# A small Pool instruction ahead of each row-sum DMA on the gpsimd queue

A Trainium2 kernel in raw Bass, reviewed for correctness before it was run.

## The reference

~~~python
import numpy as np
import jax
import jax.numpy as jnp
def _softmax(x, axis=-1):
    return jax.nn.softmax(x, axis=axis)
def _gelu(x):
    return jax.nn.gelu(x, approximate=True)
def _silu(x):
    return jax.nn.silu(x)
def _sigmoid(x):
    return jax.nn.sigmoid(x)
def _layernorm(x, axis=-1, eps=1e-5):
    m = jnp.mean(x, axis=axis, keepdims=True)
    v = jnp.var(x, axis=axis, keepdims=True)
    return (x - m) / jnp.sqrt(v + eps)
def _scatter_add(tgt, idx, src, axis=0):
    return tgt.at[idx].add(src)
def _segment_sum(src, seg, n):
    return jax.ops.segment_sum(src, seg, n)
kernel_name = 'mk_conv_seq_d1_conv_nchw128_1a1f66'
def setup_inputs(seed: int = 0):
    np.random.seed(seed)
    _w = jnp.asarray
    def _rec_inputs():
        import jax
        import jax.numpy as jnp
        _gk = jax.random.key(seed)
        x = -0.0003957 + 1 * jax.random.normal(jax.random.fold_in(_gk, 1), (32, 128, 56, 56), jnp.float32)
        return x
    x = _rec_inputs()
    def _L0_conv_setup():
        import jax, jax.numpy as jnp
        import numpy as np
        POOL_K = 8
        THRESH = 0.05
        EPS = 1e-05
        def _round_ste(x):
            return x + jax.lax.stop_gradient(jnp.round(x) - x)
        def _quant_act_uint(x, scale, bits):
            n = 2.0 ** bits - 1.0
            return jnp.clip(_round_ste(x / scale), 0.0, n) * scale
        def _quant_weight_per_oc(w, bits):
            n = 2.0 ** (bits - 1) - 1.0
            s = jnp.max(jnp.abs(w), axis=(1, 2, 3), keepdims=True) / n
            return jnp.clip(_round_ste(w / s), -n, n) * s
        def _conv(x, w):
            return jax.lax.conv_general_dilated(x, w, window_strides=(1, 1), padding=((1, 1), (1, 1)), dimension_numbers=('NCHW', 'OIHW', 'NCHW'))
        def _predictor_mask(x):
            B, C, H, W = x.shape
            pooled = x.reshape(B, C, H // POOL_K, POOL_K, W // POOL_K, POOL_K).mean(axis=(3, 5))
            m = pooled >= THRESH
            m = jnp.repeat(jnp.repeat(m, POOL_K, axis=2), POOL_K, axis=3)
            return jax.lax.stop_gradient(m)
        key = jax.random.key(seed)
        k1, k2, k3 = jax.random.split(key, 3)
        x = jax.random.normal(k1, (32, 128, 56, 56), jnp.float32)
        w_high = jax.random.normal(k2, (128, 128, 3, 3), jnp.float32) * 0.05
        w_low = jax.random.normal(k3, (128, 128, 3, 3), jnp.float32) * 0.05
        return {'x': x, 'w_high': w_high, 'w_low': w_low, 'act_scale_high': jnp.float32(0.02), 'act_scale_low': jnp.float32(0.04)}
    _L0_conv_all = _L0_conv_setup()
    _L0_conv_in = {k: v for k, v in _L0_conv_all.items() if k in ('w_high', 'w_low', 'act_scale_high', 'act_scale_low', )}
    del _L0_conv_all
    return {
        "x": x,
        "L0_conv_w_high": _L0_conv_in["w_high"],
        "L0_conv_w_low": _L0_conv_in["w_low"],
        "L0_conv_act_scale_high": _L0_conv_in["act_scale_high"],
        "L0_conv_act_scale_low": _L0_conv_in["act_scale_low"],
    }
def reference(x, L0_conv_w_high, L0_conv_w_low, L0_conv_act_scale_high, L0_conv_act_scale_low):
    import jax
    import jax.numpy as jnp
    def _L0_conv_ref(x, w_high, w_low, act_scale_high, act_scale_low):
        import jax, jax.numpy as jnp
        import numpy as np
        POOL_K = 8
        THRESH = 0.05
        EPS = 1e-05
        def _round_ste(x):
            return x + jax.lax.stop_gradient(jnp.round(x) - x)
        def _quant_act_uint(x, scale, bits):
            n = 2.0 ** bits - 1.0
            return jnp.clip(_round_ste(x / scale), 0.0, n) * scale
        def _quant_weight_per_oc(w, bits):
            n = 2.0 ** (bits - 1) - 1.0
            s = jnp.max(jnp.abs(w), axis=(1, 2, 3), keepdims=True) / n
            return jnp.clip(_round_ste(w / s), -n, n) * s
        def _conv(x, w):
            return jax.lax.conv_general_dilated(x, w, window_strides=(1, 1), padding=((1, 1), (1, 1)), dimension_numbers=('NCHW', 'OIHW', 'NCHW'))
        def _predictor_mask(x):
            B, C, H, W = x.shape
            pooled = x.reshape(B, C, H // POOL_K, POOL_K, W // POOL_K, POOL_K).mean(axis=(3, 5))
            m = pooled >= THRESH
            m = jnp.repeat(jnp.repeat(m, POOL_K, axis=2), POOL_K, axis=3)
            return jax.lax.stop_gradient(m)
        mask = _predictor_mask(x)
        x_high = jnp.where(mask, x, EPS)
        x_low = jnp.where(mask, EPS, x)
        y_high = _conv(_quant_act_uint(x_high, act_scale_high, 8), _quant_weight_per_oc(w_high, 8))
        y_low = _conv(_quant_act_uint(x_low, act_scale_low, 4), _quant_weight_per_oc(w_low, 4))
        return y_high + y_low
    def _gn(v, G=32, eps=1e-5):
        B_, C_, H_, W_ = v.shape
        g = v.reshape(B_, G, C_ // G, H_, W_)
        m = jnp.mean(g, axis=(2, 3, 4), keepdims=True)
        s = jnp.var(g, axis=(2, 3, 4), keepdims=True)
        return ((g - m) / jnp.sqrt(s + eps)).reshape(v.shape)
    def _ln_c(v, eps=1e-6):
        m = jnp.mean(v, axis=1, keepdims=True)
        s = jnp.var(v, axis=1, keepdims=True)
        return (v - m) / jnp.sqrt(s + eps)
    def _ln_t(v, eps=1e-5):
        m = jnp.mean(v, axis=-1, keepdims=True)
        s = jnp.var(v, axis=-1, keepdims=True)
        return (v - m) / jnp.sqrt(s + eps)
    def _to_tokens(v):
        B_, C_, H_, W_ = v.shape
        return v.reshape(B_, C_, H_ * W_).transpose(0, 2, 1)
    def _from_tokens(t, like):
        B_, C_, H_, W_ = like.shape
        return t.transpose(0, 2, 1).reshape(B_, C_, H_, W_)
    x = _L0_conv_ref(x, L0_conv_w_high, L0_conv_w_low, L0_conv_act_scale_high, L0_conv_act_scale_low)
    return x
_drawn_inputs = setup_inputs
def setup_inputs(seed=0):
    import zlib
    import numpy as np
    out = dict(_drawn_inputs(seed))
    spreads = {}
    factors = {}
    for name, (base, spread) in spreads.items():
        noise = np.random.default_rng([zlib.crc32(name.encode()), seed]).standard_normal(out[name].shape)
        drawn = base * np.exp(spread * noise) if base else spread * noise
        out[name] = jnp.asarray(drawn.astype(out[name].dtype))
    for name, factor in factors.items():
        out[name] = (out[name] * factor).astype(out[name].dtype)
    return out
~~~

## The kernel before

This version passed the check below.

~~~python
from contextlib import ExitStack
import concourse.bass as bass
from concourse import mybir
ALU = mybir.AluOpType
ACT = mybir.ActivationFunctionType
AX = mybir.AxisListType
F32 = mybir.dt.float32
F16 = mybir.dt.float16
I16 = mybir.dt.int16
POOL = 8
THRESH = 0.05
EPS = 1e-5
TAPS = 9
BITS = {"h": (8, 8), "l": (4, 4)}
def conv_program(nc, x, w_high, w_low, scales, y):
    B, C, H, W = x.shape
    OC = w_high.shape[0]
    P = 128
    assert C == P and OC == P and H == 56 and W == 56 and B % 2 == 0 and B >= 6
    BY, BX = H // POOL, W // POOL
    HW = H * W
    PITCH = W + 2
    ODD = (H // 2 + 1) * PITCH + 4
    PLANE = 2 * ODD
    PAIRS = H // 2
    BAND = ((0, 8), (8, 8), (16, 4), (20, 8))
    BANDS = len(BAND)
    N_MAX = 8 * W
    assert N_MAX <= 512 and sum(count for _, count in BAND) == PAIRS
    SUMS = PAIRS * PITCH + 2
    CUT = (0, 3, BY)
    PART = [(CUT[q], CUT[q + 1]) for q in range(2)]
    FAST = (3,)
    MATS = TAPS + 12
    G21, G01, GP, GM = TAPS, TAPS + 3, TAPS + 6, TAPS + 9
    FIRST_MATS = TAPS + 6
    BORDERS = 8
    TILES = 3
    xd = x.rearrange("b c h w -> b c (h w)")
    yd = y.rearrange("b c h w -> b c (h w)")
    with ExitStack() as ctx:
        def sb(name, shape, dt):
            return ctx.enter_context(nc.sbuf_tensor(name, shape, dt))
        def sem(name):
            return ctx.enter_context(nc.semaphore(name))
        psum = ctx.enter_context(nc.psum_tensor("psum", [P, 8, 512], F32))
        BANK = [{"A": 4 * s, "B": 4 * s + 1, "T": 4 * s + 2,
                 "M0": 4 * s, "M3": 4 * s + 1, "M1": 4 * s + 2, "M2": 4 * s + 3} for s in range(2)]
        xbuf = [sb(f"xbuf{p}", [P, HW], F32) for p in range(2)]
        ybuf = [sb(f"ybuf{p}", [P, HW], F32) for p in range(2)]
        rounded = {k: [sb(f"rounded_{k}{p}", [P, HW], I16) for p in range(2)] for k in "hl"}
        clipped = {k: sb(f"clipped_{k}", [P, HW], F16) for k in "hl"}
        plane = {k: [sb(f"plane_{k}{p}", [P, PLANE], F16) for p in range(2)] for k in "hl"}
        rowsum = {k: [sb(f"rowsum_{k}{p}", [P, SUMS], F16) for p in range(2)] for k in "hl"}
        outer = {k: {b: [sb(f"outer_{k}{b}{p}", [P, 2, BAND[b][1] * PITCH + 2], F16) for p in range(2)] for b in FAST} for k in "hl"}
        inner = {k: {b: [sb(f"inner_{k}{b}{p}", [P, BAND[b][1] * PITCH + 2], F16) for p in range(2)] for b in FAST}
                 for k in "hl"}
        pooled = sb("pooled", [P, BY * BX], F32)
        chosen = sb("chosen", [P, BY * BX], F16)
        mask = {k: [sb(f"mask_{k}{p}", [P, BY, W], F16) for p in range(2)] for k in "hl"}
        shared = [sb(f"shared{s}", [P, N_MAX], F32) for s in range(2)]
        upper = sb("upper", [P, N_MAX], F32)
        lower = sb("lower", [P, N_MAX], F32)
        outer_taps = {k: sb(f"outer_taps_{k}", [P, 3, C], F16) for k in "hl"}
        half_taps = {k: sb(f"half_taps_{k}", [P, 3, C], F16) for k in "hl"}
        neg_out_scale = sb("neg_out_scale", [P, 1], F32)
        wraw = {k: sb(f"wraw_{k}", [P, TAPS, C], F32) for k in "hl"}
        wint = {k: sb(f"wint_{k}", [P, TAPS, C], I16) for k in "hl"}
        wq = {k: sb(f"wq_{k}", [P, MATS, C], F16) for k in "hl"}
        wT = {k: sb(f"wT_{k}", [P, MATS, OC], F16) for k in "hl"}
        ident = sb("ident", [P, P], F16)
        zero = sb("zero", [P, 1], F16)
        warm = sb("warm", [P, 1], F16)
        act_scales_sb = sb("act_scales", [P, 2], F32)
        act_scale = {k: act_scales_sb[:, j:j + 1] for j, k in enumerate("lh")}
        inv_act = {k: sb(f"inv_act_{k}", [P, 1], F32) for k in "hl"}
        eps_int = {k: sb(f"eps_int_{k}", [P, 1], I16) for k in "hl"}
        q_eps = {k: sb(f"q_eps_{k}", [P, 1], F32) for k in "hl"}
        neg_q_eps = {k: sb(f"neg_q_eps_{k}", [P, 1], F32) for k in "hl"}
        w_max = {k: sb(f"w_max_{k}", [P, 1], F32) for k in "hl"}
        w_scale = {k: sb(f"w_scale_{k}", [P, 1], F32) for k in "hl"}
        w_inv = {k: sb(f"w_inv_{k}", [P, 1], F32) for k in "hl"}
        ones = sb("ones", [P, 1], F16)
        one = sb("one", [P, 1], F32)
        out_scale = {k: sb(f"out_scale_{k}", [P, 1], F32) for k in "hl"}
        inv_high = sb("inv_high", [P, 1], F32)
        ratio = sb("ratio", [P, 1], F32)
        eps_sum = {k: sb(f"eps_sum_{k}", [P, 1], F32) for k in "hl"}
        bias_part = {k: sb(f"bias_part_{k}", [P, 1], F32) for k in "hl"}
        bias = sb("bias", [P, 1], F32)
        s_scales = sem("scales_loaded")
        s_w = {k: sem(f"w_loaded_{k}") for k in "hl"}
        s_ident = sem("ident_ready")
        s_chain = {e: sem(f"setup_chain_{e}") for e in ("vector", "gpsimd")}
        s_w_inv = {k: sem(f"w_inv_ready_{k}") for k in "hl"}
        s_act = sem("act_scales_ready")
        s_border = [sem(f"borders_ready{p}") for p in range(2)]
        s_w_sum = {k: sem(f"w_sum_ready_{k}") for k in "hl"}
        s_eps_sum = {k: sem(f"eps_sum_ready_{k}") for k in "hl"}
        s_out_scales = sem("out_scales_ready")
        s_ratio = sem("ratio_ready")
        s_bias = sem("bias_ready")
        s_wq = {k: sem(f"wq_ready_{k}") for k in "hl"}
        s_wt = {k: sem(f"w_transposed_{k}") for k in "hl"}
        s_wT = {k: sem(f"wT_ready_{k}") for k in "hl"}
        s_x_start = sem("x_start_loaded")
        s_x = [sem(f"x_loaded{p}") for p in range(2)]
        s_pooled = sem("x_pooled")
        s_chosen = sem("blocks_chosen")
        s_mask = {k: sem(f"mask_ready_{k}") for k in "hl"}
        s_round = {k: sem(f"rounded_ready_{k}") for k in "hl"}
        s_clip = {k: sem(f"clipped_ready_{k}") for k in "hl"}
        s_plane = {k: sem(f"plane_ready_{k}") for k in "hl"}
        s_diff = {k: sem(f"differences_ready_{k}") for k in "hl"}
        s_upper = sem("upper_ready")
        s_lower = sem("lower_ready")
        s_neg = sem("neg_out_scale_ready")
        s_taps = {k: sem(f"tap_sums_ready_{k}") for k in "hl"}
        s_rowsum = {k: sem(f"rowsum_ready_{k}") for k in "hl"}
        s_rows_copied = {k: sem(f"row_sums_begun_{k}") for k in "hl"}
        s_rows_summed = {k: sem(f"row_sums_landed_{k}") for k in "hl"}
        s_low = sem("low_product")
        s_low_inner = sem("low_inner_products")
        s_scaled = sem("low_scaled")
        s_scaled_inner = sem("low_inner_scaled")
        s_high = sem("high_product")
        s_shared = sem("shared_ready")
        s_out = sem("y_rows_ready")
        s_stored = [sem(f"y_stored{p}") for p in range(2)]
        block = ctx.enter_context(nc.Block())
        def rows(flat, at, stride, count):
            return bass.AP(flat.tensor, flat.offset + at, [list(flat.ap[0]), [stride, count], [1, W]])
        PRODUCTS = {"T": ((None, 3),), "A": ((0, 0), (2, G21)), "B": ((1, G01), (3, 6)),
                    "M1": ((None, GP),), "M2": (("d1-d2", GM),), "M0": (("d0-d2", 0),), "M3": (("d1-d3", 6),)}
        def moving(k, p, band, row, dx):
            t0, count = BAND[band]
            if row == "d1-d2":
                return rows(inner[k][band][p][:, :], 1 + dx, PITCH, count)
            if row in ("d0-d2", "d1-d3"):
                return rows(outer[k][band][p][:, int(row == "d1-d3"), :], 1 + dx, PITCH, count)
            if row is None:
                return rows(rowsum[k][p][:, :], t0 * PITCH + 1 + dx, PITCH, count)
            return rows(plane[k][p][:, :], row % 2 * ODD + (t0 + row // 2) * PITCH + 1 + dx, PITCH, count)
        def columns(band):
            return BAND[band][1] * W
        def fast_index(n, band):
            return len(FAST) * (n - 1) + FAST.index(band)
        def prepared(n, q=1):
            return n + 1 + q
        def first_image(n):
            return isinstance(n, int) and n == 0
        def fast(n, band):
            return band in FAST and not first_image(n)
        def early(n):
            return isinstance(n, int) and n < 2
        def over_images(eng, body):
            body(0, 0, 2)
            body(0, 1, 2)
            with eng.Fori(1, B // 2 - 1) as i:
                body(i, 0, 2)
                body(i, 1, 2)
            body(B // 2 - 1, 0, 1)
            body(B // 2 - 1, 1, 0)
        TURN_BANKS = {"l": (3, 7, 3), "h": (4, 5, 3)}
        TURNS = ((0, 8), (8, FIRST_MATS), (FIRST_MATS, MATS))
        w_sum = {"l": psum[:, 3, 0:1], "h": psum[:, 7, 0:1]}
        def setup_link(eng, name):
            count = [0]
            def link(ins):
                count[0] += 1
                ins.then_inc(s_chain[name], 1)
                eng.wait_ge(s_chain[name], count[0])
            return link
        @block.sync
        def _(sp):
            cut = PART[0][1] * POOL * W
            sp.dma_start(act_scales_sb[:, :], scales).then_inc(s_scales, 16)
            sp.dma_start(wraw["l"][:, :, :], w_low).then_inc(s_w["l"], 16)
            sp.dma_start(xbuf[0][:, 0:cut], xd[0, :, 0:cut]).then_inc(s_x_start, 16)
            sp.dma_start(wraw["h"][:, :, :], w_high).then_inc(s_w["h"], 16)
            sp.dma_start(xbuf[0][:, cut:HW], xd[0, :, cut:HW]).then_inc(s_x[0], 16)
            sp.dma_start(xbuf[1][:, :], xd[1, :, :]).then_inc(s_x[1], 16)
            def value(n, v):
                return v if isinstance(n, int) else sp.snap(v)
            def load_after(i, p):
                n = 2 * i + p
                sp.wait_ge(s_pooled, value(n, prepared(n)))
                sp.wait_ge(s_round["l"], value(n, 2 * n + 2))
                sp.wait_ge(s_round["h"], value(n, 2 * n + 2))
                sp.dma_start(xbuf[p][:, :], xd[bass.ds(2 * i + p + 2, 1), :, :].rearrange("b c n -> (b c) n")
                             ).then_inc(s_x[p], 16)
            half = 2 * BAND[2][0] * W
            PARTS = ((0, half), (half, HW))
            def store(i, p, part):
                n = 2 * i + p
                a, b = PARTS[part]
                sp.wait_ge(s_out, 8 * n + 4 * part + 4)
                sp.dma_start(yd[bass.ds(n, 1), :, a:b].rearrange("b c n -> (b c) n"), ybuf[p][:, a:b]
                             ).then_inc(s_stored[p], 16)
            load_after(0, 0)
            load_after(0, 1)
            def step(i, p, load=True):
                store(i, p, 0)
                if load:
                    load_after(i + 1, p)
                store(i, p, 1)
            step(0, 0)
            step(0, 1)
            with sp.Fori(1, B // 2 - 2) as i:
                step(i, 0)
                step(i, 1)
            for i in range(B // 2 - 2, B // 2):
                step(i, 0, load=False)
                step(i, 1, load=False)
            sp.wait_ge(s_stored[0], 32 * (B // 2))
            sp.wait_ge(s_stored[1], 32 * (B // 2))
        @block.gpsimd
        def _(pool):
            nc.gpsimd.memset(zero[:, :], 0.0).then_inc(s_ident, 1)
            nc.gpsimd.memset(ones[:, :], 1.0).then_inc(s_ident, 1)
            nc.gpsimd.memset(one[:, :], 1.0).then_inc(s_ident, 1)
            nc.gpsimd.memset(ident[:, :], 0.0).then_inc(s_ident, 1)
            pool.wait_ge(s_ident, 4)
            nc.gpsimd.affine_select(out=ident[:, :], in_=ident[:, :], compare_op=ALU.not_equal, fill=1.0,
                                    base=0, pattern=[[-1, P]], channel_multiplier=1).then_inc(s_ident, 1)
            pool.wait_ge(s_act, 1)
            def borders(p):
                for k in "lh":
                    flat = plane[k][p][:, :]
                    last = H // 2 * PITCH
                    sides = bass.AP(flat.tensor, flat.offset + 2 * PITCH,
                                    [list(flat.ap[0]), [ODD - PITCH, 2], [PITCH, H // 2 - 1], [1, 2]])
                    for part in (flat[:, 0:PITCH + 2], sides, flat[:, last + PITCH:ODD + 2],
                                 flat[:, ODD + last:PLANE]):
                        shape = list(part.shape)
                        src = zero[:, :]
                        for _ in shape[2:]:
                            src = src.unsqueeze(2)
                        nc.gpsimd.tensor_scalar(part, src.to_broadcast(shape), neg_q_eps[k][:, 0:1], 1.0, ALU.add,
                                                ALU.mult).then_inc(s_border[p], 1)
            link = setup_link(pool, "gpsimd")
            borders(0)
            for k in "lh":
                pool.wait_ge(s_w_inv[k], 1)
                nc.gpsimd.tensor_tensor(out_scale[k][:, :], w_scale[k][:, :], act_scale[k], ALU.mult
                                        ).then_inc(s_out_scales, 1)
            borders(1)
            pool.wait_ge(s_out_scales, 2)
            for k in "lh":
                pool.wait_ge(s_eps_sum[k], 1)
                link(nc.gpsimd.tensor_tensor(bias_part[k][:, :], eps_sum[k][:, :], out_scale[k][:, :], ALU.mult))
            nc.gpsimd.tensor_tensor(bias[:, :], bias_part["h"][:, :], bias_part["l"][:, :], ALU.add
                                    ).then_inc(s_bias, 1)
            def begin_row_sums(k, n, p):
                if early(n):
                    pool.wait_ge(s_border[p], BORDERS)
                pool.wait_ge(s_plane[k], 2 * prepared(n))
                nc.gpsimd.dma_start(rowsum[k][p][:, :], plane[k][p][:, ODD:ODD + SUMS]).then_inc(s_rows_copied[k], 16)
            def add_row_sums(k, n, p):
                pool.wait_ge(s_rows_copied[k], 16 * n)
                nc.gpsimd.dma_start(rowsum[k][p][:, :], plane[k][p][:, PITCH:PITCH + SUMS], accum_op=ALU.add
                                    ).then_inc(s_rows_summed[k], 16)
            def body(i, p, ahead):
                n = 2 * i + p
                if ahead > 0:
                    begin_row_sums("l", n + 1, 1 - p)
                    begin_row_sums("h", n + 1, 1 - p)
                    add_row_sums("l", n + 1, 1 - p)
                    add_row_sums("h", n + 1, 1 - p)
            over_images(pool, body)
        @block.tensor
        def _(pe):
            pe.wait_ge(s_ident, 5)
            def turn_weights(k, m):
                t0, t1 = TURNS[m]
                bank = psum[:, TURN_BANKS[k][m], :].bitcast(F16)
                for t in range(t0, t1):
                    last = nc.tensor.transpose(bank[:, (t - t0) * OC:(t - t0 + 1) * OC], wq[k][:, t, :], ident[:, :])
                last.then_inc(s_wt[k], 1)
            def sum_weights(k):
                pe.wait_ge(s_wT[k], 2)
                for t in range(TAPS):
                    last = nc.tensor.matmul(w_sum[k], wT[k][:, t, :], ones[:, :], start=(t == 0), stop=(t == TAPS - 1))
                last.then_inc(s_w_sum[k], 1)
            def products(k, p, band, tile):
                out = psum[:, BANK[band % 2][tile], 0:columns(band)]
                parts = [(row, mat + dx, dx) for row, mat in PRODUCTS[tile] for dx in range(3)]
                for j, (row, mat, dx) in enumerate(parts):
                    last = nc.tensor.matmul(out, wT[k][:, mat, :], moving(k, p, band, row, dx),
                                            start=(k == "l" and j == 0), stop=(j == len(parts) - 1),
                                            skip_group_check=True)
                return last
            def wait_prepared(k, n, band):
                if first_image(n):
                    pe.wait_ge(s_rowsum[k], 1 if band == 0 else 2)
                elif band == 0:
                    pe.wait_ge(s_rows_summed[k], 16 * n)
            def low(n, p, band):
                g = BANDS * n + band
                new = not (first_image(n) and band < 2)
                wait_prepared("l", n, band)
                if new:
                    pe.wait_ge(s_shared, g - 1)
                if fast(n, band):
                    if early(n):
                        pe.wait_ge(s_wT["l"], 3)
                    pe.wait_ge(s_diff["l"], 2 * fast_index(n, band) + 2)
                    products("l", p, band, "M1")
                    products("l", p, band, "M2").then_inc(s_low_inner, 1)
                    pe.wait_ge(s_out, 2 * g - 3)
                    products("l", p, band, "M0")
                    pe.wait_ge(s_out, 2 * g - 2)
                    products("l", p, band, "M3").then_inc(s_low, 1)
                else:
                    products("l", p, band, "T")
                    if new:
                        pe.wait_ge(s_out, 2 * g - 3)
                    products("l", p, band, "A")
                    if new:
                        pe.wait_ge(s_out, 2 * g - 2)
                    products("l", p, band, "B").then_inc(s_low, 1)
            def high(n, p, band):
                g = BANDS * n + band
                wait_prepared("h", n, band)
                if fast(n, band):
                    if early(n):
                        pe.wait_ge(s_wT["h"], 3)
                    pe.wait_ge(s_diff["h"], 2 * fast_index(n, band) + 2)
                    pe.wait_ge(s_scaled_inner, fast_index(n, band) + 1)
                    products("h", p, band, "M1").then_inc(s_high, 1)
                    products("h", p, band, "M2")
                    pe.wait_ge(s_scaled, g + 1)
                    products("h", p, band, "M0").then_inc(s_high, 1)
                    products("h", p, band, "M3").then_inc(s_high, 1)
                else:
                    pe.wait_ge(s_scaled, g + 1)
                    for tile in "TAB":
                        products("h", p, band, tile).then_inc(s_high, 1)
            pe.wait_ge(s_wq["l"], 3)
            turn_weights("l", 0)
            turn_weights("l", 1)
            def body(i, p, _):
                n = 2 * i + p
                if early(n):
                    pe.wait_ge(s_border[p], BORDERS)
                for pair in range(BANDS // 2):
                    if first_image(n) and pair == 0:
                        pe.wait_ge(s_wT["l"], 2)
                        low(n, p, 0)
                        pe.wait_ge(s_wq["h"], 3)
                        turn_weights("h", 0)
                        turn_weights("h", 1)
                        sum_weights("l")
                        sum_weights("h")
                        high(n, p, 0)
                        low(n, p, 1)
                        high(n, p, 1)
                    else:
                        low(n, p, 2 * pair)
                        low(n, p, 2 * pair + 1)
                        high(n, p, 2 * pair)
                        high(n, p, 2 * pair + 1)
                    if first_image(n):
                        k = "lh"[pair]
                        pe.wait_ge(s_wq[k], 5)
                        if k == "l":
                            pe.wait_ge(s_eps_sum["l"], 1)
                        else:
                            pe.wait_ge(s_wT["l"], 3)
                        turn_weights(k, 2)
            over_images(pe, body)
        def elements(q):
            if q is None:
                return slice(0, HW)
            return slice(PART[q][0] * POOL * W, PART[q][1] * POOL * W)
        @block.scalar
        def _(act):
            def quantise(k, i, p, q):
                n = 2 * i + p
                if first_image(n):
                    part = elements(q)
                    if q == 0:
                        act.wait_ge(s_x_start, 16)
                    else:
                        act.wait_ge(s_x[p], 16)
                else:
                    part = slice(q * HW // 2, (q + 1) * HW // 2)
                    if q == 0:
                        act.wait_ge(s_x[p], 16 * i + 16)
                        if not early(n):
                            act.wait_ge(s_clip[k], prepared(n - 2))
                nc.scalar.activation(rounded[k][p][:, part], xbuf[p][:, part], ACT.Relu,
                                     scale=inv_act[k][:, 0:1]).then_inc(s_round[k], 1)
            def masks(n, p, q=None):
                a0, a1 = (0, BY) if q is None else PART[q]
                act.wait_ge(s_chosen, prepared(n, 1 if q is None else q))
                for k, sign, offset in (("l", -1.0, one[:, 0:1]), ("h", 1.0, 0.0)):
                    if not early(n):
                        act.wait_ge(s_plane[k], 2 * prepared(n - 2))
                    nc.scalar.activation(mask[k][p][:, a0:a1, :].rearrange("p a (b x) -> p (a b) x", x=POOL),
                                         chosen[:, a0 * BX:a1 * BX].unsqueeze(2).to_broadcast([P, (a1 - a0) * BX, POOL]),
                                         ACT.Identity, scale=sign, bias=offset).then_inc(s_mask[k], 1)
            def turned_weights(k, m):
                t0, t1 = TURNS[m]
                act.wait_ge(s_wt[k], m + 1)
                bank = psum[:, TURN_BANKS[k][m], :].bitcast(F16)
                nc.scalar.copy(wT[k][:, t0:t1, :], bank[:, 0:(t1 - t0) * OC].rearrange("p (t o) -> p t o", o=OC)
                               ).then_inc(s_wT[k], 1)
            act.wait_ge(s_ident, 4)
            nc.scalar.activation(warm[:, :], zero[:, :], ACT.Relu)
            act.wait_ge(s_act, 1)
            quantise("l", 0, 0, 0)
            quantise("h", 0, 0, 0)
            masks(0, 0, 0)
            for m in range(2):
                turned_weights("l", m)
            quantise("l", 0, 0, 1)
            quantise("h", 0, 0, 1)
            for m in range(2):
                turned_weights("h", m)
            def scale_banks(bank, count, band):
                banks = psum[:, bank:bank + count, 0:columns(band)]
                return nc.scalar.activation(banks, banks, ACT.Identity, scale=ratio[:, 0:1])
            def low_scaled(n, band):
                g = BANDS * n + band
                first = BANK[band % 2]["A"]
                if first_image(n) and band == 0:
                    act.wait_ge(s_ratio, 1)
                if fast(n, band):
                    act.wait_ge(s_low_inner, fast_index(n, band) + 1)
                    scale_banks(first + 2, 2, band).then_inc(s_scaled_inner, 1)
                    act.wait_ge(s_low, g + 1)
                    scale_banks(first, 2, band).then_inc(s_scaled, 1)
                else:
                    act.wait_ge(s_low, g + 1)
                    scale_banks(first, 3, band).then_inc(s_scaled, 1)
            def shared_tile(n, band):
                g = BANDS * n + band
                if first_image(n) and band == 0:
                    act.wait_ge(s_bias, 1)
                act.wait_ge(s_high, TILES * g + 1)
                nc.scalar.activation(shared[band % 2][:, 0:columns(band)], psum[:, BANK[band % 2]["T"], 0:columns(band)],
                                     ACT.Identity, bias=bias[:, 0:1], scale=out_scale["h"][:, 0:1]
                                     ).then_inc(s_shared, 1)
            def body(i, p, ahead):
                n = 2 * i + p
                if first_image(n):
                    low_scaled(n, 0)
                    for k in "lh":
                        act.wait_ge(s_w_sum[k], 1)
                        nc.scalar.activation(eps_sum[k][:, :], w_sum[k], ACT.Identity, scale=q_eps[k][:, 0:1]
                                             ).then_inc(s_eps_sum[k], 1)
                    masks(0, 0, 1)
                    shared_tile(n, 0)
                    quantise("l", 0, 1, 0)
                    quantise("l", 0, 1, 1)
                    low_scaled(n, 1)
                    quantise("h", 0, 1, 0)
                    shared_tile(n, 1)
                    quantise("h", 0, 1, 1)
                    turned_weights("l", 2)
                    masks(1, 1)
                    for q in range(2):
                        quantise("l", 1, 0, q)
                    low_scaled(n, 2)
                    low_scaled(n, 3)
                    shared_tile(n, 2)
                    shared_tile(n, 3)
                    for q in range(2):
                        quantise("h", 1, 0, q)
                    turned_weights("h", 2)
                    return
                if ahead > 0:
                    masks(n + 1, 1 - p)
                if ahead > 1:
                    quantise("l", i + 1, p, 0)
                low_scaled(n, 0)
                if ahead > 1:
                    quantise("l", i + 1, p, 1)
                low_scaled(n, 1)
                shared_tile(n, 0)
                if ahead > 1:
                    quantise("h", i + 1, p, 0)
                shared_tile(n, 1)
                if ahead > 1:
                    quantise("h", i + 1, p, 1)
                low_scaled(n, 2)
                low_scaled(n, 3)
                shared_tile(n, 2)
                shared_tile(n, 3)
            over_images(act, body)
        @block.vector
        def _(dve):
            link = setup_link(dve, "vector")
            def act_scales():
                dve.wait_ge(s_scales, 16)
                for k in "lh":
                    top = 2.0 ** BITS[k][0] - 1.0
                    link(nc.vector.reciprocal(inv_act[k][:, :], act_scale[k]))
                    link(nc.vector.tensor_scalar(eps_int[k][:, :], inv_act[k][:, :], EPS, 0.0, ALU.mult, ALU.max))
                    link(nc.vector.tensor_scalar(q_eps[k][:, :], eps_int[k][:, :], top, None, ALU.min))
                    last = nc.vector.tensor_scalar(neg_q_eps[k][:, :], q_eps[k][:, :], -1.0, None, ALU.mult)
                    if k == "l":
                        link(last)
                    else:
                        last.then_inc(s_act, 1)
            def weights(k):
                dve.wait_ge(s_w[k], 16)
                link(nc.vector.tensor_reduce(w_max[k][:, :], wraw[k][:, :, :].rearrange("p t c -> p (t c)"), AX.X,
                                             ALU.max, apply_absolute_value=True))
                link(nc.vector.tensor_scalar(w_scale[k][:, :], w_max[k][:, :], 1.0 / (2.0 ** (BITS[k][1] - 1) - 1.0),
                                             None, ALU.mult))
                nc.vector.reciprocal(w_inv[k][:, :], w_scale[k][:, :]).then_inc(s_w_inv[k], 1)
                dve.wait_ge(s_w_inv[k], 1)
                top = 2.0 ** (BITS[k][1] - 1) - 1.0
                link(nc.vector.tensor_scalar(wint[k][:, :, :], wraw[k][:, :, :], w_inv[k][:, 0:1], None, ALU.mult))
                nc.vector.tensor_scalar(wq[k][:, 0:TAPS, :], wint[k][:, :, :], top, -top,
                                        ALU.min, ALU.max).then_inc(s_wq[k], 1)
                dve.wait_ge(s_wq[k], 1)
                for at, of in ((G21, 6), (G01, 0)):
                    nc.vector.tensor_tensor(wq[k][:, at:at + 3, :], wq[k][:, of:of + 3, :], wq[k][:, 3:6, :],
                                            ALU.subtract).then_inc(s_wq[k], 1)
            def fast_weights(k):
                dve.wait_ge(s_wq[k], 1)
                nc.vector.tensor_tensor(outer_taps[k][:, :, :], wq[k][:, 0:3, :], wq[k][:, 6:9, :], ALU.add
                                        ).then_inc(s_taps[k], 1)
                nc.vector.tensor_scalar(half_taps[k][:, :, :], wq[k][:, 3:6, :], 0.5, None, ALU.mult
                                        ).then_inc(s_taps[k], 1)
                dve.wait_ge(s_taps[k], 2)
                for at, op in ((GP, ALU.add), (GM, ALU.subtract)):
                    nc.vector.scalar_tensor_tensor(wq[k][:, at:at + 3, :], outer_taps[k][:, :, :], 0.5,
                                                   half_taps[k][:, :, :], ALU.mult, op).then_inc(s_wq[k], 1)
            def low_ratio():
                dve.wait_ge(s_out_scales, 2)
                link(nc.vector.reciprocal(inv_high[:, :], out_scale["h"][:, :]))
                nc.vector.tensor_tensor(ratio[:, :], out_scale["l"][:, :], inv_high[:, :], ALU.mult
                                        ).then_inc(s_ratio, 1)
                nc.vector.tensor_scalar(neg_out_scale[:, :], out_scale["h"][:, :], -1.0, None, ALU.mult
                                        ).then_inc(s_neg, 1)
            def pool_blocks(i, p, q=None):
                n = 2 * i + p
                a0, a1 = (0, BY) if q is None else PART[q]
                if first_image(n) and q == 0:
                    dve.wait_ge(s_x_start, 16)
                else:
                    dve.wait_ge(s_x[p], 16 * i + 16)
                nc.vector.tensor_reduce(
                    pooled[:, a0 * BX:a1 * BX].rearrange("p (a b) -> p a b", b=BX),
                    xbuf[p][:, elements(q)].rearrange("p (a y b x) -> p a b y x", y=POOL, b=BX, x=POOL),
                    AX.XY, ALU.add).then_inc(s_pooled, 1)
            def choose(n, q=None):
                a0, a1 = (0, BY) if q is None else PART[q]
                dve.wait_ge(s_pooled, prepared(n, 1 if q is None else q))
                if not first_image(n):
                    for k in "hl":
                        dve.wait_ge(s_mask[k], prepared(n - 1))
                nc.vector.tensor_scalar(chosen[:, a0 * BX:a1 * BX], pooled[:, a0 * BX:a1 * BX], 1.0 / POOL ** 2, THRESH,
                                        ALU.mult, ALU.is_ge).then_inc(s_chosen, 1)
            def clip(k, n, p, q=None):
                dve.wait_ge(s_round[k], 2 * n + 2 if q is None else q + 1)
                nc.vector.tensor_scalar(clipped[k][:, elements(q)], rounded[k][p][:, elements(q)],
                                        2.0 ** BITS[k][0] - 1.0, q_eps[k][:, 0:1], ALU.min, ALU.subtract
                                        ).then_inc(s_clip[k], 1)
            def apply_mask(k, n, p, q=None):
                a0, a1 = (0, BY) if q is None else PART[q]
                dve.wait_ge(s_clip[k], prepared(n, 1 if q is None else q))
                dve.wait_ge(s_mask[k], prepared(n, 1 if q is None else q))
                if not early(n):
                    dve.wait_ge(s_high, TILES * BANDS * (n - 1))
                for y, at in ((0, ODD), (1, PITCH)):
                    nc.vector.tensor_tensor(
                        rows(plane[k][p][:, :], at + a0 * POOL // 2 * PITCH + 2, PITCH, (a1 - a0) * POOL // 2
                             ).rearrange("p (a y) w -> p a y w", y=POOL // 2),
                        clipped[k][:, elements(q)].rearrange("p (a y s w) -> p a y s w", y=POOL // 2, s=2, w=W
                                                             )[:, :, :, y, :],
                        mask[k][p][:, a0:a1, :].unsqueeze(2).to_broadcast([P, a1 - a0, POOL // 2, W]),
                        ALU.mult).then_inc(s_plane[k], 1)
            def row_sums(k, q):
                p = 0
                a0, a1 = PART[q]
                at, size = a0 * POOL // 2 * PITCH, (a1 - a0) * POOL // 2 * PITCH + 2
                dve.wait_ge(s_border[p], BORDERS)
                dve.wait_ge(s_plane[k], 2 * prepared(0, q))
                flat = plane[k][p][:, :]
                nc.vector.tensor_tensor(rowsum[k][p][:, at:at + size], flat[:, ODD + at:ODD + at + size],
                                        flat[:, PITCH + at:PITCH + at + size], ALU.add).then_inc(s_rowsum[k], 1)
            def differences(k, n, p, band):
                if early(n):
                    dve.wait_ge(s_border[p], BORDERS)
                dve.wait_ge(s_plane[k], 2 * prepared(n))
                flat = plane[k][p][:, :]
                t0, count = BAND[band]
                at, size = t0 * PITCH, count * PITCH + 2
                both = flat.rearrange("p (s n) -> p s n", s=2)
                nc.vector.tensor_tensor(outer[k][band][p][:, :, :], both[:, :, at:at + size],
                                        both[:, :, at + PITCH:at + PITCH + size], ALU.subtract).then_inc(s_diff[k], 1)
                nc.vector.tensor_tensor(inner[k][band][p][:, :], flat[:, ODD + at:ODD + at + size],
                                        flat[:, PITCH + at:PITCH + at + size], ALU.subtract).then_inc(s_diff[k], 1)
            def y_rows(p, band, e):
                t0, count = BAND[band]
                return rows(ybuf[p][:, :], (2 * t0 + e) * W, 2 * W, count)
            def tile(band, name):
                return psum[:, BANK[band % 2][name], 0:columns(band)]
            def by_rows(flat):
                return flat.rearrange("p (t w) -> p t w", w=W)
            def fast_rows(n, p, band):
                g = BANDS * n + band
                f = fast_index(n, band)
                dve.wait_ge(s_shared, g + 1)
                dve.wait_ge(s_high, TILES * g + 2)
                for to, scale, ready in ((upper, neg_out_scale, s_upper), (lower, out_scale["h"], s_lower)):
                    nc.vector.scalar_tensor_tensor(to[:, 0:columns(band)], tile(band, "M2"), scale[:, 0:1],
                                                   shared[band % 2][:, 0:columns(band)], ALU.mult, ALU.add
                                                   ).then_inc(ready, 1)
                for e, name, scale, part, ready in ((0, "M0", out_scale["h"], upper, s_upper),
                                                    (1, "M3", neg_out_scale, lower, s_lower)):
                    dve.wait_ge(s_high, TILES * g + 2 + e)
                    dve.wait_ge(ready, f + 1)
                    nc.vector.scalar_tensor_tensor(y_rows(p, band, e), by_rows(tile(band, name)), scale[:, 0:1],
                                                   by_rows(part[:, 0:columns(band)]), ALU.mult, ALU.add
                                                   ).then_inc(s_out, 1)
            def out_row(n, p, band, e):
                g = BANDS * n + band
                if e == 0:
                    dve.wait_ge(s_shared, g + 1)
                dve.wait_ge(s_high, TILES * g + 2 + e)
                nc.vector.scalar_tensor_tensor(y_rows(p, band, e), by_rows(tile(band, "AB"[e])), out_scale["h"][:, 0:1],
                                               by_rows(shared[band % 2][:, 0:columns(band)]), ALU.mult, ALU.add
                                               ).then_inc(s_out, 1)
            def out_rows(n, p, band):
                if fast(n, band):
                    fast_rows(n, p, band)
                else:
                    out_row(n, p, band, 0)
                    out_row(n, p, band, 1)
            act_scales()
            weights("l")
            pool_blocks(0, 0, 0)
            choose(0, 0)
            clip("l", 0, 0, 0)
            apply_mask("l", 0, 0, 0)
            row_sums("l", 0)
            weights("h")
            clip("h", 0, 0, 0)
            apply_mask("h", 0, 0, 0)
            row_sums("h", 0)
            low_ratio()
            pool_blocks(0, 0, 1)
            choose(0, 1)
            for k in "lh":
                clip(k, 0, 0, 1)
            for k in "lh":
                apply_mask(k, 0, 0, 1)
                row_sums(k, 1)
            def body(i, p, ahead):
                n = 2 * i + p
                m, mp = n + 1, 1 - p
                if first_image(n):
                    pool_blocks(0, 1)
                    out_rows(n, p, 0)
                    choose(1)
                    clip("l", m, mp)
                    clip("h", m, mp)
                    out_rows(n, p, 1)
                    for k in "lh":
                        fast_weights(k)
                    pool_blocks(1, 0)
                    choose(2)
                    apply_mask("l", m, mp)
                    out_rows(n, p, 2)
                    apply_mask("h", m, mp)
                    out_rows(n, p, 3)
                    for k in "lh":
                        differences(k, m, mp, 3)
                    return
                if ahead > 0:
                    clip("l", m, mp)
                    clip("h", m, mp)
                    apply_mask("l", m, mp)
                    apply_mask("h", m, mp)
                if not early(n):
                    dve.wait_ge(s_stored[p], 32 * i)
                out_rows(n, p, 0)
                out_row(n, p, 1, 0)
                if ahead > 0:
                    differences("l", m, mp, 3)
                out_row(n, p, 1, 1)
                if ahead > 0:
                    differences("h", m, mp, 3)
                if ahead > 1:
                    pool_blocks(i + 1, p)
                    choose(n + 2)
                out_rows(n, p, 2)
                out_rows(n, p, 3)
            over_images(dve, body)
def kernel(x, L0_conv_w_high, L0_conv_w_low, L0_conv_act_scale_high, L0_conv_act_scale_low):
    import numpy as np
    import concourse.bacc as bacc
    from concourse.bass_utils import run_bass_kernel_spmd
    nc = bacc.Bacc("TRN2", target_bir_lowering=False, num_devices=1)
    arrays, args = {}, []
    for name, a in (("x", x), ("w_high", L0_conv_w_high), ("w_low", L0_conv_w_low),
                    ("scales", np.tile(np.stack([L0_conv_act_scale_low, L0_conv_act_scale_high]), (128, 1)))):
        if a.ndim == 4 and name != "x":
            a = np.transpose(a, (0, 2, 3, 1)).reshape(a.shape[0], TAPS, a.shape[1])
        a = np.ascontiguousarray(a)
        arrays[name] = a
        args.append(nc.dram_tensor(name, a.shape, mybir.dt.from_np(a.dtype), kind="ExternalInput").ap())
    b, _, h, w = arrays["x"].shape
    y = nc.dram_tensor("y", (b, arrays["w_high"].shape[0], h, w), F32, kind="ExternalOutput").ap()
    conv_program(nc, *args, y)
    result = run_bass_kernel_spmd(nc, [arrays], core_ids=[0])
    return result.results[0]["y"]
~~~

## The change

Each of the four row-sum DMAs that the Pool engine starts per image now has a short Pool instruction between its semaphore wait and its `dma_start`. The helper `step()` adds the constant tile `one` to itself into a new [P, 1] scratch tile, `taken`, whose value nobody uses. The wait is then taken by an ordinary Pool instruction, and the DMA follows it in the Pool stream. The row sums, the convolution and every semaphore count stay as they were.

~~~diff
--- before.py
+++ after.py
@@ -81,8 +81,9 @@
         w_scale = {k: sb(f"w_scale_{k}", [P, 1], F32) for k in "hl"}
         w_inv = {k: sb(f"w_inv_{k}", [P, 1], F32) for k in "hl"}
         ones = sb("ones", [P, 1], F16)
         one = sb("one", [P, 1], F32)
+        taken = sb("taken", [P, 1], F32)
         out_scale = {k: sb(f"out_scale_{k}", [P, 1], F32) for k in "hl"}
         inv_high = sb("inv_high", [P, 1], F32)
         ratio = sb("ratio", [P, 1], F32)
         eps_sum = {k: sb(f"eps_sum_{k}", [P, 1], F32) for k in "hl"}
@@ -250,15 +251,19 @@
                 pool.wait_ge(s_eps_sum[k], 1)
                 link(nc.gpsimd.tensor_tensor(bias_part[k][:, :], eps_sum[k][:, :], out_scale[k][:, :], ALU.mult))
             nc.gpsimd.tensor_tensor(bias[:, :], bias_part["h"][:, :], bias_part["l"][:, :], ALU.add
                                     ).then_inc(s_bias, 1)
+            def step():
+                nc.gpsimd.tensor_tensor(taken[:, :], one[:, :], one[:, :], ALU.add)
             def begin_row_sums(k, n, p):
                 if early(n):
                     pool.wait_ge(s_border[p], BORDERS)
                 pool.wait_ge(s_plane[k], 2 * prepared(n))
+                step()
                 nc.gpsimd.dma_start(rowsum[k][p][:, :], plane[k][p][:, ODD:ODD + SUMS]).then_inc(s_rows_copied[k], 16)
             def add_row_sums(k, n, p):
                 pool.wait_ge(s_rows_copied[k], 16 * n)
+                step()
                 nc.gpsimd.dma_start(rowsum[k][p][:, :], plane[k][p][:, PITCH:PITCH + SUMS], accum_op=ALU.add
                                     ).then_inc(s_rows_summed[k], 16)
             def body(i, p, ahead):
                 n = 2 * i + p
~~~

## The check

The check is the build for the chip, then a run in the instruction-level simulator with its race detector on. The run must end, and the outputs must be finite and agree with the reference within bounds. The ways it can end:

A. it passes
B. a data race: two accesses to the same memory (SBUF, PSUM or DRAM) that nothing orders, a PSUM bank conflict among them
C. a semaphore race: a wait that different increments can meet, or an increment or clear that is not ordered with a wait and can change what the wait sees
D. deadlock or hang: instructions wait on each other for ever, whether the build finds the cycle, the simulator stops, or the run times out
E. NaN or inf turns up in an output or on the way
F. wrong values: finite, but they differ from the reference by more than the check allows
G. a read of memory that was never written or still holds another tile's data, or an access out of bounds
H. the build refuses the kernel: no space, an operand or instruction that the hardware rules do not allow, or a check of the builder such as low-precision accumulation
I. the chip stops the program with an error

## The review, before the run

The change adds one SBUF tile, `taken`, and one Pool instruction that runs before each of four DMAs per body. The DMA lines, the waits and all increments are unchanged, so the risk lies in the new instruction's operands and in whether the waits still gate the DMAs.

**Writes to `taken`.** The only writer is `nc.gpsimd.tensor_tensor(taken[:, :], one[:, :], one[:, :], ALU.add)`, and nobody reads the tile. `over_images` runs `body` with `ahead > 0` for n = 0..30, so there are 31 × 4 = 124 writes to the same four bytes per partition. The instruction has no `then_inc`, so it raises no semaphore itself to report that a write has landed.

Between consecutive writes, with n = 0:
- First "l", then "h". The only wait between them is `pool.wait_ge(s_plane["h"], 6)`, met by DVE masking. DVE does not depend on `step()`, so this wait says nothing about the first write.
- "h", then the first `add_row_sums`. The wait is `s_rows_copied["l"] >= 16`. That is the completion of a DMA issued after the first step, and the DMA neither reads `taken` nor waits for it.
- The two adds. The wait is `s_rows_copied["h"] >= 16`, with the same objection.

The successive writes are therefore write-after-write on one engine, ordered by program order alone.

Elsewhere the kernel does not rely on program order for SBUF hazards on one engine. `setup_link` waits after each chained operation. `ident` is filled, then `pool.wait_ge(s_ident, 4)` precedes the in-place `affine_select`. `pooled`, `clipped`, `upper` and `lower` are rewritten only after a semaphore path. The visible exception is matmul accumulation in PSUM, on another engine, so the passing version does not show that Pool program order is accepted.

The GPSIMD Engine Reference in the Trainium skill says completion gates only what waits on an instruction's semaphore and does not hold back the next Pool instruction. On the chip each core rewrites its own partitions with the same 2.0, so the value cannot suffer. A detector that counts an access as finished only through a semaphore would still report the pair. A detector that accepts in-order writes of one engine would pass it.

**Reads of `one`.** It is filled by `memset` with `s_ident`, and Pool waits for 4 before anything else. ScalarE only reads it as the bias in `masks`. Safe.

**Gating of the DMAs.** Each wait stays ahead of its DMA in the same Pool stream, with `step()` in between. The copy still follows `s_plane`, and the accumulate still follows `s_rows_copied`. Safe if the stream issues in order.

**Counts.** For image 1, `2 * prepared(1)` is 6. Image 0 gives 4 increments of `s_plane` and image 1 gives 2. `s_rows_copied` and `s_rows_summed` each gain 16 per image from image 1 on, matching `16 * n`. `step()` increments nothing, so no wait can be met early.

**Deadlock.** `step()` waits for nothing of its own and adds no edge. Safe.

**Space and build.** The large tiles come to about 188 KB per partition, below the roughly 208 KiB usable, and `taken` adds 4 bytes plus padding. An fp32 `tensor_tensor` on Pool is already used for `out_scale` and `bias`. There is no PSUM operand. Safe.

**Numerics and uninitialised reads.** The data path to `y` is untouched, and `taken` is never read. Safe.

**Port sharing.** Two SBUF inputs on Pool can contend with DVE, which costs time and not correctness.

The place that deserves the least trust is the repeated write of `taken`, first between `begin_row_sums("l", ...)` and `begin_row_sums("h", ...)`. No line of the code closes it.

Chances: A 0.40, B 0.53, C 0.01, D 0.02, E 0.005, F 0.01, G 0.005, H 0.015, I 0.005.

Forecast: B

## The result

The version failed with a data race.

~~~text
RaceCondition: Single-core race (core 0)
WRITE(taken) without proper synchronization with prior op WRITE(taken) which is Pool instruction #32, but this WRITE is only synchronized with Pool instructions through #31.
Prior Instruction I-222 :  PL TensorTensor wait:S[plane_ready_l]>=6 out=[dt.float32@taken_set:[[1, 128], [1, 1]]] in=[dt.float32@one_set:[[1, 128], [1, 1]], dt.float32@one_set:[[1, 128], [1, 1]]] op=AluOpType.add 
Current Instruction I-226 :  PL TensorTensor wait:S[plane_ready_h]>=6 out=[dt.float32@taken_set:[[1, 128], [1, 1]]] in=[dt.float32@one_set:[[1, 128], [1, 1]], dt.float32@one_set:[[1, 128], [1, 1]]] op=AluOpType.add 
~~~

## The repair

A later version passed the same check. Against the failing version:

~~~diff
--- before.py
+++ after.py
@@ -82,7 +82,6 @@
         w_inv = {k: sb(f"w_inv_{k}", [P, 1], F32) for k in "hl"}
         ones = sb("ones", [P, 1], F16)
         one = sb("one", [P, 1], F32)
-        taken = sb("taken", [P, 1], F32)
         out_scale = {k: sb(f"out_scale_{k}", [P, 1], F32) for k in "hl"}
         inv_high = sb("inv_high", [P, 1], F32)
         ratio = sb("ratio", [P, 1], F32)
@@ -252,17 +251,18 @@
                 link(nc.gpsimd.tensor_tensor(bias_part[k][:, :], eps_sum[k][:, :], out_scale[k][:, :], ALU.mult))
             nc.gpsimd.tensor_tensor(bias[:, :], bias_part["h"][:, :], bias_part["l"][:, :], ALU.add
                                     ).then_inc(s_bias, 1)
-            def step():
-                nc.gpsimd.tensor_tensor(taken[:, :], one[:, :], one[:, :], ALU.add)
+            def step(n):
+                if not isinstance(n, int):
+                    pool.snap(n)
             def begin_row_sums(k, n, p):
                 if early(n):
                     pool.wait_ge(s_border[p], BORDERS)
                 pool.wait_ge(s_plane[k], 2 * prepared(n))
-                step()
+                step(n)
                 nc.gpsimd.dma_start(rowsum[k][p][:, :], plane[k][p][:, ODD:ODD + SUMS]).then_inc(s_rows_copied[k], 16)
             def add_row_sums(k, n, p):
                 pool.wait_ge(s_rows_copied[k], 16 * n)
-                step()
+                step(n)
                 nc.gpsimd.dma_start(rowsum[k][p][:, :], plane[k][p][:, PITCH:PITCH + SUMS], accum_op=ALU.add
                                     ).then_inc(s_rows_summed[k], 16)
             def body(i, p, ahead):
~~~

## Which parts matter

Each of these was run through the same check:

- the repair without its part at lines 85 to 85 (from `taken = sb("taken", [P, 1], F32)`) of the failing version: passed the check

## Why

The fault is the body of the helper, `nc.gpsimd.tensor_tensor(taken[:, :], one[:, :], one[:, :], ALU.add)`. Every call writes the same [P, 1] tile, and no call carries a `then_inc`. No semaphore reports directly that one of these writes has finished, and after its setup Pool issues no other compute instruction that raises one.

The reported pair is the first two calls. In `body(0, 0, 2)`, n is 0 and `ahead > 0`, so Pool runs `begin_row_sums("l", 1, 1)` and then `begin_row_sums("h", 1, 1)`. The threshold is `2 * prepared(1)`, and `prepared(1)` is 1 + 1 + 1 = 3, so each waits for 6. These are the two waits that the tool prints, `S[plane_ready_l]>=6` on I-222 and `S[plane_ready_h]>=6` on I-226.

The events on Pool run as follows:
1. Pool waits on `s_plane["l"]` and issues the first write of `taken`.
2. It issues the "l" copy DMA.
3. It waits on `s_plane["h"]` and issues the second write of `taken`.

The wait in step 3 is met by DVE's `apply_mask`; the wait on `s_border[1]` just ahead of it is met by `borders(1)`, which Pool issued before the first write. DVE waits on nothing that the first write raises, since that write raises nothing. The second write is thus ordered after earlier Pool work only. The tool states this as "only synchronized with Pool instructions through #31", while the earlier write is "Pool instruction #32". Program order on one engine did not count as ordering for two writes to the same SBUF bytes.

The repair replaces the arithmetic with `pool.snap(n)`, and only where `n` is not a Python int. `snap` turns a register into a value, so `step(n)` has no SBUF output and the racing pair no longer exists. This cures the race and does not hide it, because the conflicting accesses are gone.

The parts of the repair weigh differently:
- Removing the `tensor_tensor` is what matters. The kernel before the change has no `step()` at all and passed the same check, so absence of the write is enough.
- The `snap` call and the `n` argument play no part in ordering `taken`. They take the place of the removed instruction inside the loop; the kernel before the change passed without them.
- Deleting `taken = sb("taken", [P, 1], F32)` has nothing to do with the fault. The repair without that part passed, so an unused tile is harmless.

Another way would be to keep the add, give it a `then_inc` on a semaphore of its own, and make Pool wait for the previous count before the next call. That was not run.

Three things are not settled. The tool reported one pair, so it is not shown whether it would also object to the later pairs, including those separated by a wait on `s_rows_copied`. Which instruction is #31 cannot be read from the message. Whether `snap` achieves what the dummy instruction was for is not shown either; the runs show only that the repaired version passes.

## On a chip

Harm on a chip looks unlikely: every write stores the same 1.0 + 1.0 in the same bytes, and nothing reads `taken`, so only the checker has cause to object. This rests on the code, and on the GPSIMD Engine Reference in the Trainium skill, which gives each Q7 core its own 16 partitions; no chip run is shown.

## The review in hindsight

The review was right, and it named the pair that the tool reported: the writes in `begin_row_sums("l", ...)` and `begin_row_sums("h", ...)`. The deciding step was to ask what each wait between two writes of `taken` proves, and to find that `s_plane["h"]` is raised by DVE, which never hears of the first write. The count of `2 * prepared(1)` as 6 matches the printed waits. The review called the wait on `s_plane["h"]` the only one between the two writes; `pool.wait_ge(s_border[p], BORDERS)` also stands there, but Pool's own `borders(1)` meets it, from before the first write, so the conclusion is the same.

What held the forecast to 0.53 was whether the detector accepts in-order writes of one engine. The review supported its answer with `setup_link`, the wait before `affine_select`, and the rewrites of `pooled`, `clipped`, `upper` and `lower`. In each of these another instruction also reads what the earlier one wrote, so none is a precedent for a pure write-after-write pair. The conclusion held all the same.

## What to carry to other kernels

When an instruction other than a TensorE matmul is added only for its side effect on an engine's queue, such as Pool's here, treat its dummy output as a real buffer: list its successive writes and name the wait or explicit drain that orders each pair. A wait between two writes helps only if its increment depends on the first write having completed; an instruction without a `then_inc` raises nothing itself, so look for a later increment that shows it has completed, and here there was none between the two writes. Program order on one engine did not satisfy the race detector here, even though the value written was constant and never read. A replacement that touches no memory removes the question.
